# Binary-convolution tokens, diagonal softmax attention and a leaf-sorted tree feed-forward

A Trainium2 kernel in raw Bass, and a series of changes to it. Each change is traced through the code, then its result is given.

The kernel treats B = 4 batches of N = 748 tokens in NU = 16 head-pair units, with semaphores placed by hand. In each unit PE writes 12 score tiles into three PSUM tensors `S`, the Vector engine takes their maxima, the Scalar engine applies the exponentials, Pool forms the low halves of queries and keys and their product, and Sync stages the score operands. The PSUM tensor `U` carries everything else in the unit loop one unit at a time: `fill` waits on `s_ue` until the earlier units are emptied, and `s_uf` announces each fill. While later units run, the batch already scored goes through weight broadcast, output projection, second normalisation, tree routing and ranking, spread over the four phases `ph`. At the end Pool scatters the rows sorted by leaf, Sync loads them back into `xs`, and the leaf outputs are scattered to `out`.

## The inputs

The reference program's inputs, by name, type and shape:

~~~text
x: float32 [4, 750, 128]
L0_tok_kernel: float32 [3, 128, 64]
L0_tok_bias: float32 [64]
L0_tok_beta: float32 [64]
L0_tok_moving_mean: float32 [64]
L0_tok_moving_var: float32 [64]
L0_attn_Wqkv: float32 [64, 1536]
L0_attn_bqkv: float32 [1536]
L0_attn_W0: float32 [512, 64]
L0_attn_b0: float32 [64]
L0_ffn_w1s: float32 [255, 64]
L0_ffn_b1s: float32 [255]
L0_ffn_w2s: float32 [255, 64, 64]
L0_ffn_b2s: float32 [255, 64]
~~~

## The kernel

This version passes the check below. Parts that the changes do not touch are left out, as marked.

~~~python
from contextlib import ExitStack
import numpy as np
import concourse.bass as bass
from concourse import mybir
B, NIN, CIN = 4, 750, 128
TAPS, D = 3, 64
N = NIN - TAPS + 1
H = 8
NPAIR = H // 2
DEPTH = 8
NODES = 2 ** DEPTH - 1
LEAVES = 2 ** (DEPTH - 1)
P = 128
NT = -(-N // P)
START = [min(t * P, N - P) for t in range(NT)]
DUP = NT * P - N
TT = B * NT
XP = 125
XB = NIN // XP
T = B * N
NP3 = 250
QN = 3 * NP3
PAD = QN + 2
XW = T + 2
G = 32
OVG = 96
STAT = LEAVES * G
SLOTS = STAT + OVG * G
ST_TILES, OV_TILES = STAT // P, OVG * G // P
F_TILES = ST_TILES + OV_TILES
C_ONE, C_W, C_H, C_ID = D, D + 1, D + 1 + DEPTH, 2 * D + 1 + DEPTH
RW = C_ID + 1
BIG = 1 << 20
LN_EPS, BN_EPS = 1e-5, 1e-3
PT = [0, 128, 160, 168]
PENT = 170
OVCOL = 3
def tower(nc, x, k_tok, bias, beta, mean, var, Wqkv, bqkv, W0, b0, w1s, b1s, w2s, b2s, rows, out, dbg):
    f32, f16, bf16, i32, u32 = (mybir.dt.float32, mybir.dt.float16, mybir.dt.bfloat16,
                                mybir.dt.int32, mybir.dt.uint32)
    ALU = mybir.AluOpType
    ACT = mybir.ActivationFunctionType
    X = mybir.AxisListType.X
    ctx = ExitStack()
    with ctx:
        def sb(name, shape, dt=f32):
            return ctx.enter_context(nc.sbuf_tensor(name, shape, dt))
        def sem(name):
            return ctx.enter_context(nc.semaphore(name))
# ... lines 50 to 56 left out
        xhT = sb("xhT", [P, XW], f16)
        wq = sb("wq", [P, 2, 3 * H * D], f16)
        q32 = sb("q32", [P, 2, PAD])
        k32 = sb("k32", [P, 2, PAD])
        qk = sb("qk", [P, NT * P])
        vT = sb("vT", [P, 8, PAD])
        avT = sb("avT", [P, NPAIR, NT * P])
        xrow = sb("xrow", [P, TT, RW])
        xT2 = sb("xT2", [D + 1, NT * P])
        lm = sb("lm", [P, 2, NT, 256])
        L, M = lm[:, 0], lm[:, 1]
        ML = sb("ML", [P, NT, 256])
        gt = sb("gt", [P, NT, LEAVES])
        m7 = sb("m7", [P, TT, LEAVES], bf16)
        run = sb("run", [P, NT + 1, LEAVES], bf16)
        xin = lm[0:XP].rearrange("p a t n -> p (a t n)")[:, 0:B * XB * CIN].rearrange(
            "p (j c) -> p j c", c=CIN)
        sgn = avT[0:XP].rearrange("p j n -> p (j n)")[:, 0:B * XB * CIN // 2].bitcast(bf16).rearrange(
            "p (j c) -> p j c", c=CIN)
        wst = vT[:].rearrange("p j n -> p (j n)")[:, 0:3 * H * D]
        xT = ML[:].rearrange("p t n -> p (t n)")[:, 0:NIN].bitcast(bf16).rearrange("p (r n) -> p r n", r=2)
        cent = sb("cent", [P, NT, D])
        sq = sb("sq", [P, NT, D])
        xhl = sb("xhl", [P, NT, 2, D], f16)
        kk = sb("kk", [P, TAPS, D])
# ... lines 82 to 123 left out
        NX = 4
        xs = vT[:].rearrange("p j n -> p (j n)")[:, 0:NX * 4 * RW].rearrange("p (r t c) -> p r t c", r=NX, t=4)
        ZW = DEPTH * D + 32
# ... lines 127 to 130 left out
        NO = 8
        yo = lm[:].rearrange("p a t n -> p (a t n)")[:, 0:NO * D].rearrange("p (r c) -> p r c", r=NO)
        ysd = lm[:].rearrange("p a t n -> p (a t n)")[:, NO * D:]
        S = [ctx.enter_context(nc.psum_tensor(f"S{i}", [P, 1024], f32)) for i in range(3)]
        U = ctx.enter_context(nc.psum_tensor("U", [P, 1024], f32))
        U_D = 1000
# ... lines 137 to 139 left out
        (s_sgn, s_xtp, s_xtc, s_cv, s_h, s_sum, s_rs, s_xn, s_hi, s_xhl, s_xhp, s_xhT, s_wq, s_bn, s_kq, s_w1p,
         s_w1c, s_hb) = [sem(n) for n in (
            "signs", "x_blocks_T", "x_blocks_copied", "conv_done", "h_ready", "ln_sums", "ln_rstd", "ln_x",
            "x_hi", "x_lo", "xhat_T", "xhat_copied", "wq_split", "bn_ready", "kq_ready", "w1_T", "w1_copied",
            "h_plus_b0")]
        (s_uf, s_ue, s_score, s_max, s_exp, s_qc, s_kc, s_lo, s_prod, s_av) = [sem(n) for n in (
            "unit_filled", "unit_emptied", "scores", "maxima", "exps", "qk_hi_q", "qk_hi_k", "qk_lo", "qk_prod",
            "av_ready")]
        s_xin = [sem(f"x_in{b}") for b in range(B)]
        s_xsr = [sem(f"rows_in{r}") for r in range(NX)]
        s_outr = [sem(f"out_written{r}") for r in range(NO)]
        s_st = [sem(f"stacks_in{r}") for r in range(3)]
        (s_ex1, s_ex2, s_at, s_h2, s_c2, s_ss2, s_xh2, s_ml, s_lg, s_m7, s_rk, s_gelu) = [sem(n) for n in (
            "diag_shifted", "diag_exp", "at_ready", "h2_ready", "ln2_squares", "ln2_sumsq", "xhat2_ready",
            "masked_logits", "path_logits", "leaf_masks", "ranks", "gelu_done")]
        (s_cnt, s_og, s_pre, s_ind, s_lam, s_goff, s_slot, s_abs, s_ovb) = [sem(n) for n in (
            "leaf_counts", "leaf_groups", "group_prefix", "group_index", "group_leaf", "group_offsets", "slots",
            "abs_logits", "ovb")]
        (s_z, s_zp, s_zc, s_y, s_yo) = [sem(n) for n in (
            "z_ready", "z_T", "zT_copied", "y_ready", "rows_out")]
        s_bz = sem("btab_margins")
        vs, ps_, as_ = sem("vector_step"), sem("pool_step"), sem("scalar_step")
        def chain(engine, s):
            n = [0]
            def link(ins):
                n[0] += 1
                ins.then_inc(s, 1)
                engine.wait_ge(s, n[0])
            return link
        def extras(u):
            b, ph = u // NPAIR - 1, u % NPAIR
            if b < 0:
                return []
            return [[("bc", b, 0), ("bc", b, 1), ("bc", b, 2)], [("bc", b, 3), ("o", b, 0)],
                    [("t", b, 0), ("l", b, 0), ("l", b, 1)], [None, None, ("r", b, 0)]][ph]
        NU = B * NPAIR
        AHEAD = 2
# ... lines 177 to 184 left out
        def diag_unit(w):
            return unit_no[("v", w + 1, 0) if w + 1 < NU else ("d", w, 0)]
        block = ctx.enter_context(nc.Block())
        @block.sync
        def _(sp):
            xv = x.rearrange("b (j p) c -> p (b j) c", p=XP)
            for b in range(B):
                sp.dma_start(xin[:, b * XB:(b + 1) * XB, :], xv[:, b * XB:(b + 1) * XB, :]).then_inc(s_xin[b], 16)
                if b == 0:
                    sp.dma_start(kk[:], k_tok.rearrange("t c o -> c t o")).then_inc(s_par, 16)
                    for n, v in enumerate((bias, beta, mean, var, b0)):
                        sp.dma_start(par[:, n, :], v.partition_broadcast(P)).then_inc(s_par, 16)
            sp.dma_start(wst[0:D, :], Wqkv).then_inc(s_w, 16)
            sp.dma_start(wst[D:P, :], Wqkv).then_inc(s_w, 16)
            for a in range(2):
                sp.dma_start(bqn[a * D:(a + 1) * D], bqkv.rearrange("(g d h) -> d g h", g=3, d=D)).then_inc(s_bq, 16)
            w0v = W0.rearrange("(d j a) o -> a d j o", j=NPAIR, a=2)
            for a in range(2):
                sp.dma_start(w0p[a * D:(a + 1) * D, :, :], w0v[a]).then_inc(s_w0, 16)
            sp.dma_start(w1n[:, 0, :], w1s[0:P, :]).then_inc(s_w1, 16)
            sp.dma_start(w1n[0:NODES - P, 1, :], w1s[P:NODES, :]).then_inc(s_w1, 16)
            sp.dma_start(w1T[D:D + 1, 0:NODES], b1s.unsqueeze(0)).then_inc(s_b1, 16)
            sp.wait_ge(s_id, 1)
            sp.dma_start(rows.rearrange("(t p) c -> p t c", p=P),
                         xrow[:, 0:1, :].to_broadcast([P, F_TILES, RW])).then_inc(s_fill, 16)
            tv = wtab[:].rearrange("p (e o) -> p e o", o=D)
            wv = w2s.rearrange("n d o -> d n o")
            for i, lv in enumerate((6, 4, 2, 0)):
                n = 2 ** lv
                dst = tv[0:D, PT[i]:PT[i] + 2 * n, :].rearrange("p (e r) o -> p e r o", r=2)
                for r in range(2):
                    sp.dma_start(dst[:, :, r, :], wv[:, n - 1:2 * n - 1, :]).then_inc(s_tab, 16)
                sp.dma_start(tv[D:P, PT[i]:PT[i] + 2 * n, :], wv[:, 2 * n - 1:4 * n - 1, :]).then_inc(s_tab, 16)
            for w in range(NU):
                r, c = w % 3, w % 2
                sp.wait_ge(s_lo, 2 * w + 2)
                if w >= 3:
                    sp.wait_ge(s_score, 2 * NT * (w - 2))
                for a in range(2):
                    src = slice(a * D, (a + 1) * D)
                    for half_ in range(2):
                        dst = slice(half_ * D, (half_ + 1) * D)
                        sp.dma_start(qst[dst, r, a, 0:QN], hl[src, c, 0, half_, 0:QN]).then_inc(s_st[r], 16)
                        sp.dma_start(kst[dst, r, :, a, 0:QN], hl[src, c, 1, :, 0:QN]).then_inc(s_st[r], 16)
            sp.wait_ge(s_score, 2 * NT * NU)
            sp.wait_ge(s_bz, 1)
            bt = btab.rearrange("p (e o) -> p e o", o=D)
            for g in range(4):
                for lv in range(DEPTH):
                    n, rep = 2 ** lv, LEAVES // 2 ** lv
                    src = b2s[n - 1:2 * n - 1, :].rearrange("(a n) o -> a n o", a=1).unsqueeze(2)
                    dst = bt[g * 8 + lv:g * 8 + lv + 1, OVCOL - g:OVCOL - g + LEAVES, :].rearrange(
                        "p (n r) o -> p n r o", r=rep)
                    sp.dma_start(dst, src.to_broadcast([1, n, rep, D])).then_inc(s_btab, 16)
            rv = rows.rearrange("(t p) c -> p t c", p=P)
            sp.wait_ge(s_seg, 16 * TT)
            for k in range(F_TILES // 4):
                if k >= NX:
                    for t in range(4 * (k - NX), 4 * (k - NX) + 4):
                        sp.wait_ge(s_outr[t % NO], 16 * (t // NO + 1))
                sp.dma_start(xs[:, k % NX], rv[:, 4 * k:4 * k + 4, :]).then_inc(s_xsr[k % NX], 16)
            for r in range(NO):
                sp.wait_ge(s_outr[r], 16 * (F_TILES // NO))
            if dbg is not None:
                sp.dma_start(dbg, xrow[:].rearrange("p t c -> p (t c)")).then_inc(s_fill, 16)
                sp.wait_ge(s_fill, 32)
        @block.gpsimd
        def _(pool):
# ... lines 253 to 286 left out
            pool.sem_inc(s_id, 1)
            pool.wait_ge(s_par, 16 * 6)
            link(gp.tensor_scalar(bnA[:], par[:, 3, :], BN_EPS, 1.0, ALU.add, ALU.mult))
            link(gp.tensor_tensor(bnA[:], bnA[:], half[:], ALU.pow))
# ... lines 291 to 300 left out
            for b in range(B):
                bt = slice(b * NT, (b + 1) * NT)
                pool.wait_ge(s_sum, b + 1)
                link(gp.tensor_scalar(ln1[:, 2, :], ln1[:, 1, :], 1.0 / D, LN_EPS, ALU.mult, ALU.add))
                gp.tensor_tensor(ln1[:, 3, :], ln1[:, 2, :], half[:, 0:NT], ALU.pow).then_inc(s_rs, 1)
                pool.wait_ge(s_hi, b + 1)
                gp.tensor_tensor(xhl[:, :, 1, :], sq[:], xhl[:, :, 0, :], ALU.subtract).then_inc(s_xhl, 1)
                gp.tensor_tensor(xrow[:, bt, C_H:C_ID], xrow[:, bt, C_H:C_ID],
                                 par[:, 4:5, :].to_broadcast([P, NT, D]), ALU.add).then_inc(s_hb, 1)
            def qk_lo(w):
                c = w % 2
                for n, (src, s_c) in enumerate(((q32, s_qc), (k32, s_kc))):
                    pool.wait_ge(s_c, w + 1)
                    gp.tensor_tensor(hl[:, c, n, 1, 0:QN], src[:, c, 0:QN], hl[:, c, n, 0, 0:QN],
                                     ALU.subtract).then_inc(s_lo, 1)
                if w >= 1:
                    pool.wait_ge(s_uf, diag_unit(w - 1) + 1)
                gp.tensor_tensor(qk[:, 0:N], q32[:, c, 0:N], k32[:, c, 0:N], ALU.mult).then_inc(s_prod, 1)
            def ln2_squares(b):
                pool.wait_ge(s_h2, b + 1)
                bt = slice(b * NT, (b + 1) * NT)
                link(gp.tensor_scalar(ln2[:, 2, :], ln2[:, 0, :], -1.0 / D, 0.0, ALU.mult, ALU.add))
                link(gp.tensor_tensor(cent[:], xrow[:, bt, C_H:C_ID],
                                      ln2[:, 2, :].unsqueeze(2).to_broadcast([P, NT, D]), ALU.add))
                gp.tensor_tensor(sq[:], cent[:], cent[:], ALU.mult).then_inc(s_c2, 1)
            def ln2_x(b):
                pool.wait_ge(s_ss2, b + 1)
                bt = slice(b * NT, (b + 1) * NT)
                link(gp.tensor_scalar(ln2[:, 2, :], ln2[:, 1, :], 1.0 / D, LN_EPS, ALU.mult, ALU.add))
                link(gp.tensor_tensor(ln2[:, 3, :], ln2[:, 2, :], half[:, 0:NT], ALU.pow))
                gp.tensor_tensor(xrow[:, bt, 0:D], cent[:],
                                 ln2[:, 3, :].unsqueeze(2).to_broadcast([P, NT, D]), ALU.mult).then_inc(s_xh2, 1)
            def routing(b):
                pool.wait_ge(s_ue, unit_no[("l", b, 1)] + 1)
                if b >= 1:
                    pool.wait_ge(s_lg, b)
                link(gp.memset(M[:, :, 0:1], 1.0))
                link(gp.tensor_scalar(gt[:, :, 0:LEAVES - 1], L[:, :, 0:LEAVES - 1], 0.0, None, ALU.is_gt))
                for lv in range(DEPTH - 1):
                    n = 2 ** lv
                    par_ = M[:, :, n - 1:2 * n - 1]
                    kid = M[:, :, 2 * n - 1:4 * n - 1].rearrange("p t (n c) -> p t n c", c=2)
                    link(gp.tensor_tensor(kid[:, :, :, 1], par_, gt[:, :, n - 1:2 * n - 1], ALU.mult))
                    link(gp.tensor_tensor(kid[:, :, :, 0], par_, kid[:, :, :, 1], ALU.subtract))
                gp.tensor_tensor(ML[:, :, 0:NODES], M[:, :, 0:NODES], L[:, :, 0:NODES], ALU.mult).then_inc(s_ml, 1)
                t0 = b * NT
                link(gp.tensor_copy(m7[:, t0:t0 + NT, :], M[:, :, LEAVES - 1:NODES]))
                link(gp.tensor_scalar(m7[:, t0 + NT - 1, :], m7[:, t0 + NT - 1, :], valid[:, 0:1], None, ALU.mult))
                if b >= 1:
                    pool.wait_ge(s_rk, b)
                    link(gp.tensor_copy(run[:, 0, :], run[:, NT, :]))
                for j in range(NT):
                    ins = gp.tensor_tensor(run[:, j + 1, :], run[:, j, :], m7[:, t0 + j, :], ALU.add)
                    link(ins)
                pool.sem_inc(s_m7, 1)
            for w in range(AHEAD):
                qk_lo(w)
            for u in range(NU + NPAIR):
                b, ph = u // NPAIR - 1, u % NPAIR
                if u == NU:
                    pool.wait_ge(s_score, 2 * NT * NU)
                    gp.memset(btab[:, 0:OVCOL * D], 0.0)
                    gp.memset(btab[:, LEAVES * D:(LEAVES + OVCOL) * D], 0.0).then_inc(s_bz, 1)
                if b >= 0 and ph == 3:
                    routing(b)
                if u + AHEAD < NU:
                    qk_lo(u + AHEAD)
                if b >= 0 and ph == 1:
                    ln2_squares(b)
                    ln2_x(b)
            pool.wait_ge(s_slot, 1)
            pool.wait_ge(s_gelu, 1)
            for t in range(TT):
                gp.indirect_dma_start(rows, bass.IndirectOffsetOnAxis(slot[:, t:t + 1].bitcast(u32), 0),
                                      xrow[:, t, :], None, bounds_check=SLOTS - 1,
                                      oob_is_err=False).then_inc(s_seg, 16)
            outf = out.rearrange("b n o -> (b n) o")
            for k in range(F_TILES):
                pool.wait_ge(s_yo, k + 1)
                ids = xs[:, (k // 4) % NX, k % 4, C_ID:C_ID + 1]
                gp.indirect_dma_start(outf, bass.IndirectOffsetOnAxis(ids.bitcast(u32), 0), yo[:, k % NO, :], None,
                                      bounds_check=T - 1, oob_is_err=False).then_inc(s_outr[k % NO], 16)
        @block.tensor
        def _(pe):
# ... lines 385 to 390 left out
            def x_blocks(b):
                pe.wait_ge(s_sgn, b + 1)
                if b >= 2:
                    pe.wait_ge(s_xtc, b - 1)
                xp = S[0][:, 512 * (b % 2):512 * (b % 2) + 384].bitcast(bf16).rearrange("p (j n) -> p j n", j=XB)
                for j in range(XB):
                    last = nc.tensor.transpose(xp[:, j, 0:XP], sgn[:, b * XB + j, :], idb[0:XP, 0:XP])
                last.then_inc(s_xtp, 1)
            def conv(b):
                pe.wait_ge(s_xtc, b + 1)
                pe.wait_ge(s_kq, 1)
                if b >= 2:
                    pe.wait_ge(s_h, b - 1)
                for j in range(NT):
                    o = 512 * (b % 2) + j * D
                    for k in range(TAPS):
                        last = mm(S[1][:, o:o + D], xT[:, b % 2, START[j] + k:START[j] + k + P], kq[:, k, :],
                                  start=(k == 0), stop=(k == TAPS - 1))
                last.then_inc(s_cv, 1)
            def xhat_T(b):
                pe.wait_ge(s_xhl, b + 1)
                if b >= 2:
                    pe.wait_ge(s_xhT, b - 1)
                xp = S[2][:, 512 * (b % 2):512 * (b % 2) + 384].bitcast(f16)
                for j in range(NT):
                    last = nc.tensor.transpose(xp[:, j * P:(j + 1) * P], xhl[:, j].rearrange("p a d -> p (a d)"),
                                               idh[:])
                last.then_inc(s_xhp, 1)
# ... lines 419 to 425 left out
            def fill(unit):
                if unit_no[unit]:
                    pe.wait_ge(s_ue, unit_no[unit])
            def project(kind, w):
                b, j = divmod(w, NPAIR)
                fill((kind, w, 0))
                base = "qkv".index(kind) * T + b * N
                for s in range(3):
                    r0, g = divmod(base + s, 3)
                    for a in range(2):
                        last = mm(U[:, 256 * s:256 * s + NP3], wq[:, a, g * H * D + j * P:g * H * D + (j + 1) * P],
                                  xhT[:, r0:r0 + NP3], start=(a == 0), stop=(a == 1))
                if kind == "v" and w >= 1:
                    last = diagonal(w - 1)
                last.then_inc(s_uf, 1)
            def diagonal(w):
                pe.wait_ge(s_prod, w + 1)
                for t in range(NT):
                    last = mm(U[:, U_D + t:U_D + t + NT + 1:NT], qk[:, START[t]:START[t] + P], sel[:],
                              start=True, stop=True)
                return last
            def broadcast(b, j):
                if j == 0:
                    pe.wait_ge(s_at, b + 1)
                fill(("bc", b, j))
                for t in range(NT):
                    for a in range(2):
                        for hd in range(2):
                            i = hd * NT + t
                            last = mm(U[hd * D:(hd + 1) * D, t * P:(t + 1) * P],
                                      ath[:, a, j, i:i + 1].to_broadcast([P, D]), idh[:],
                                      start=(a == 0), stop=(a == 1))
                last.then_inc(s_uf, 1)
            def out_proj(b):
                if b == 0:
                    pe.wait_ge(s_w0, 32)
                pe.wait_ge(s_av, NPAIR * (b + 1))
                fill(("o", b, 0))
                for t in range(NT):
                    for j in range(NPAIR):
                        last = mm(U[:, t * D:(t + 1) * D], avT[:, j, t * P:(t + 1) * P], w0p[:, j, :],
                                  start=(j == 0), stop=(j == NPAIR - 1))
                last.then_inc(s_uf, 1)
            def x2_T(b):
                pe.wait_ge(s_xh2, b + 1)
                fill(("t", b, 0))
                for t in range(NT):
                    last = nc.tensor.transpose(U[0:D + 1, t * P:(t + 1) * P], xrow[:, b * NT + t, 0:D + 1], idf[:])
                last.then_inc(s_uf, 1)
            def logits(b, n):
                fill(("l", b, n))
                if n == 0:
                    pe.wait_ge(s_w1c, 1)
                    pe.wait_ge(s_b1, 16)
                for t in range(3):
                    last = mm(U[:, t * 256:(t + 1) * 256], xT2[:, (3 * n + t) * P:(3 * n + t + 1) * P], w1T[:],
                              start=True, stop=True)
                last.then_inc(s_uf, 1)
            def ranks(b):
                pe.wait_ge(s_m7, b + 1)
                fill(("r", b, 0))
                for t in range(NT):
                    mm(U[:, t * P:(t + 1) * P], tri[:], m7[:, b * NT + t, :], start=True, stop=False)
                    last = mm(U[:, t * P:(t + 1) * P], ones[:], run[:, t, :], start=False, stop=True)
                last.then_inc(s_uf, 1)
            def extra(u, n):
                es = extras(u)
                if n >= len(es) or es[n] is None:
                    return
                kind, b, k = es[n]
                if kind == "bc":
                    broadcast(b, k)
                elif kind == "o":
                    out_proj(b)
                elif kind == "t":
                    x2_T(b)
                elif kind == "l":
                    logits(b, k)
                else:
                    ranks(b)
            def scores(u, i):
                hd, t = divmod(i, NT)
                n = 2 * NT * u + i
                if i == 0:
                    pe.wait_ge(s_st[u % 3], 16 * 8 * (u // 3 + 1))
                if n >= 3:
                    pe.wait_ge(s_exp, n - 2)
                for a in range(2):
                    for c0, c1 in ((0, 512), (512, N)):
                        last = mm(S[n % 3][:, c0:c1], kst[:, u % 3, a, hd, START[t]:START[t] + P],
                                  qst[:, u % 3, hd, c0:c1], start=(a == 0), stop=(a == 1))
                last.then_inc(s_score, 1)
            pe.wait_ge(s_xhT, B)
            pe.wait_ge(s_wq, 1)
            pe.wait_ge(s_w1c, 1)
            for w in range(AHEAD):
                for kind in "qkv":
                    project(kind, w)
            for u in range(NU + NPAIR):
                for i in range(2 * NT):
                    if u < NU:
                        scores(u, i)
                    if i in (1, 3, 5) and u + AHEAD < NU:
                        project("qkv"[i // 2], u + AHEAD)
                    if i == 5 and u + AHEAD == NU:
                        fill(("d", NU - 1, 0))
                        diagonal(NU - 1).then_inc(s_uf, 1)
                    if i in (7, 9, 11):
                        extra(u, (i - 7) // 2)
            pe.wait_ge(s_m7, B)
            pe.wait_ge(s_ue, len(units))
            mm(U[:, 0:1], run[:, NT, :], ones[:, 0:1], start=True, stop=True).then_inc(s_cnt, 1)
            pe.wait_ge(s_og, 1)
            mm(U[:, 128:256], og[:].to_broadcast([P, P]), tri[:], start=True, stop=True)
            mm(U[:, 256:257], tri_i[:], og[:], start=True, stop=True).then_inc(s_pre, 1)
            pe.wait_ge(s_ind, 1)
            mm(U[0:1, 512:512 + OVG], ones[:, 0:1], ind[:], start=True, stop=True).then_inc(s_lam, 1)
            tv = wtab[:].rearrange("p (e o) -> p e o", o=D)
            pe.wait_ge(s_tab, 16 * 12)
            pe.wait_ge(s_btab, 16 * 32)
            def z_T(k):
                pe.wait_ge(s_z, k + 1)
                if k >= 2:
                    pe.wait_ge(s_zc, k - 1)
                zp = S[0][:, 512 * (k % 2):512 * (k % 2) + 512]
                ep = S[1][0:32, 512 * (k % 2):512 * (k % 2) + P]
                for i in range(4):
                    nc.tensor.transpose(zp[:, i * P:(i + 1) * P], z[:, k % 2, i * P:(i + 1) * P], idf[:])
                nc.tensor.transpose(ep, z[:, k % 2, 512:ZW], idf[:]).then_inc(s_zp, 1)
# ... lines 555 to 589 left out
        def _(act):
# ... lines 591 to 595 left out
            def x_copy(b):
                act.wait_ge(s_xtp, b + 1)
                if b >= 2:
                    act.wait_ge(s_cv, b - 1)
                xp = S[0][:, 512 * (b % 2):512 * (b % 2) + 384].bitcast(bf16).rearrange("p (j n) -> p j n", j=XB)
                sc_.copy(xT[:, b % 2, :].rearrange("p (j n) -> p j n", j=XB), xp[:, :, 0:XP]).then_inc(s_xtc, 1)
# ... lines 602 to 614 left out
            def diag_copy(w):
                b, j = divmod(w, NPAIR)
                if b >= 2 and j == 0:
                    act.wait_ge(s_ex1, b - 1)
                return sc_.copy(dg[:, b % 2, j, :], U[:, U_D:U_D + 2 * NT])
            def qkv_out(kind, w):
                b, j = divmod(w, NPAIR)
                if w == 0:
                    act.wait_ge(s_bn, 2)
                act.wait_ge(s_uf, unit_no[(kind, w, 0)] + 1)
                if kind != "v" and w >= 2:
                    act.wait_ge(s_prod, w - 1)
                if kind == "v" and w >= 8:
                    act.wait_ge(s_av, w - 7)
                dst = {"q": q32[:, w % 2, 0:QN], "k": k32[:, w % 2, 0:QN], "v": vT[:, w % 8, 0:QN]}[kind]
                base = "qkv".index(kind) * T + b * N
                for s in range(3):
                    g = (base + s) % 3
                    bv = (bq8 if kind == "q" else bq)[:, g * NPAIR + j:g * NPAIR + j + 1]
                    last = sc_.activation(dst.rearrange("p (n s) -> p n s", s=3)[:, :, s],
                                          U[:, 256 * s:256 * s + NP3], ACT.Identity, bias=bv,
                                          scale=D ** -0.5 if kind == "q" else 1.0)
                if kind == "v" and w >= 1:
                    last = diag_copy(w - 1)
                last.then_inc(s_ue, 1)
            def exps(u, i):
                n = 2 * NT * u + i
                b, j = divmod(u, NPAIR)
                act.wait_ge(s_max, n + 1)
                if i == 0 and j == 0 and b >= 2:
                    act.wait_ge(s_at, b - 1)
                sc_.activation(S[n % 3][:, 0:N], S[n % 3][:, 0:N], ACT.Exp, bias=nm[:, b % 2, j, i:i + 1],
                               accum_out=sm[:, b % 2, j, i:i + 1]).then_inc(s_exp, 1)
            def diag_exp(b):
                act.wait_ge(s_ex1, b + 1)
                sc_.activation(at[:, b % 2], at[:, b % 2], ACT.Exp).then_inc(s_ex2, 1)
            def extra(u, n):
                es = extras(u)
                if n >= len(es) or es[n] is None:
                    return
                kind, b, k = es[n]
                if kind == "t":
                    act.wait_ge(s_uf, unit_no[("t", b, 0)] + 1)
                    sc_.copy(xT2[:], U[0:D + 1, 0:NT * P]).then_inc(s_ue, 1)
                elif kind == "l":
                    act.wait_ge(s_uf, unit_no[("l", b, k)] + 1)
                    if b >= 1 and k == 0:
                        act.wait_ge(s_m7, b)
                    sc_.copy(L[:, 3 * k:3 * k + 3, :].rearrange("p t n -> p (t n)"),
                             U[:, 0:768]).then_inc(s_ue, 1)
            for w in range(AHEAD):
                for kind in "qkv":
                    qkv_out(kind, w)
            for u in range(NU + NPAIR):
                for i in range(2 * NT):
                    if u < NU:
                        exps(u, i)
                    if i in (0, 2, 4) and u + AHEAD < NU:
                        qkv_out("qkv"[i // 2], u + AHEAD)
                    if i == 4 and u + AHEAD == NU:
                        act.wait_ge(s_uf, unit_no[("d", NU - 1, 0)] + 1)
                        diag_copy(NU - 1).then_inc(s_ue, 1)
                    if i == 2 and u % NPAIR == 0 and u >= NPAIR:
                        diag_exp(u // NPAIR - 1)
                    if i in (6, 8, 10):
                        extra(u, (i - 6) // 2)
            act.wait_ge(s_abs, 1)
            sc_.activation(xrow[:, :, C_W:C_H], lg[:], ACT.Gelu).then_inc(s_gelu, 1)
            for k in range(F_TILES):
                act.wait_ge(s_zp, k + 1)
                if k >= 3:
                    act.wait_ge(s_y, k - 2)
                zp = S[0][:, 512 * (k % 2):512 * (k % 2) + 512]
                ep = S[1][0:32, 512 * (k % 2):512 * (k % 2) + P]
                sc_.copy(zT[:, k % 3, :], zp)
                sc_.copy(eT[:, k % 3, :], ep).then_inc(s_zc, 1)
        @block.vector
        def _(dve):
            v = nc.vector
            link = chain(dve, vs)
            def signs(b):
                dve.wait_ge(s_xin[b], 16)
                v.tensor_scalar(sgn[:, b * XB:(b + 1) * XB, :], xin[:, b * XB:(b + 1) * XB, :], 0.0, 0.5,
                                ALU.is_ge, ALU.subtract).then_inc(s_sgn, 1)
# ... lines 699 to 702 left out
            for b in range(B):
# ... lines 704 to 711 left out
                if b == 0:
                    dve.wait_ge(s_fill, 16)
                v.tensor_tensor(hv, cv, bnA[:].unsqueeze(1).to_broadcast([P, NT, D]), ALU.mult).then_inc(s_h, 1)
                dve.wait_ge(s_h, b + 1)
                link(v.tensor_tensor(hv, hv, bnC[:].unsqueeze(1).to_broadcast([P, NT, D]), ALU.add))
# ... lines 717 to 726 left out
                if b == 0:
# ... lines 728 to 741 left out
                    v.tensor_scalar(bq8[:], bq[:], D ** -0.5, None, ALU.mult).then_inc(s_bn, 1)
            def hi_cast(kind, w):
                n = "qk".index(kind)
                dve.wait_ge(s_ue, unit_no[(kind, w, 0)] + 1)
                if w >= 2:
                    dve.wait_ge(s_st[(w - 2) % 3], 16 * 8 * ((w - 2) // 3 + 1))
                v.tensor_copy(hl[:, w % 2, n, 0, 0:QN], (q32, k32)[n][:, w % 2, 0:QN]).then_inc((s_qc, s_kc)[n], 1)
            def maxima(u, i):
                n = 2 * NT * u + i
                b, j = divmod(u, NPAIR)
                dve.wait_ge(s_score, n + 1)
                v.tensor_reduce(nm[:, b % 2, j, i:i + 1], S[n % 3][:, 0:N], X, ALU.max, negate=True).then_inc(s_max, 1)
            def diag_weights(b):
                dve.wait_ge(s_exp, 2 * NT * NPAIR * (b + 1))
                dve.wait_ge(s_ue, diag_unit(NPAIR * b + NPAIR - 1) + 1)
                v.reciprocal(sm[:, b % 2], sm[:, b % 2])
                v.tensor_tensor(at[:, b % 2], dg[:, b % 2], nm[:, b % 2], ALU.add).then_inc(s_ex1, 1)
            def diag_scale(b):
                dve.wait_ge(s_ex2, b + 1)
                link(v.tensor_tensor(at[:, b % 2], at[:, b % 2], sm[:, b % 2], ALU.mult))
                if b >= 1:
                    dve.wait_ge(s_uf, unit_no[("bc", b - 1, NPAIR - 1)] + 1)
                link(v.tensor_copy(ath[:, 0], at[:, b % 2]))
                v.tensor_tensor(ath[:, 1], at[:, b % 2], ath[:, 0], ALU.subtract).then_inc(s_at, 1)
            def extra(u, n):
                es = extras(u)
                if n >= len(es) or es[n] is None:
                    return
                kind, b, k = es[n]
                bt = slice(b * NT, (b + 1) * NT)
                if kind == "bc":
                    dve.wait_ge(s_uf, unit_no[("bc", b, k)] + 1)
                    if b >= 1 and k == 0:
                        dve.wait_ge(s_uf, unit_no[("o", b - 1, 0)] + 1)
                    c = START[-1]
                    e = (NT - 1) * P
                    vt = vT[:, (NPAIR * b + k) % 8, :]
                    v.tensor_tensor(avT[:, k, 0:e], vt[:, 0:e], U[:, 0:e], ALU.mult)
                    v.tensor_tensor(avT[:, k, e:], vt[:, c:N], U[:, e:NT * P], ALU.mult).then_inc(s_av, 1)
                    dve.wait_ge(s_av, NPAIR * b + k + 1)
                    dve.sem_inc(s_ue, 1)
                elif kind == "o":
                    dve.wait_ge(s_uf, unit_no[("o", b, 0)] + 1)
                    dve.wait_ge(s_hb, b + 1)
                    hv = xrow[:, bt, C_H:C_ID]
                    v.tensor_tensor(hv, U[:, 0:NT * D].rearrange("p (t d) -> p t d", t=NT), hv,
                                    ALU.add).then_inc(s_ue, 1)
                    dve.wait_ge(s_ue, unit_no[("o", b, 0)] + 1)
                    v.tensor_reduce(ln2[:, 0, :], hv, X, ALU.add).then_inc(s_h2, 1)
                elif kind == "r":
                    dve.wait_ge(s_uf, unit_no[("r", b, 0)] + 1)
                    rm = ML[:, :, 0:LEAVES]
                    v.tensor_tensor(rm, U[:, 0:NT * P].rearrange("p (t n) -> p t n", t=NT), m7[:, bt, :],
                                    ALU.mult).then_inc(s_ue, 1)
                    dve.wait_ge(s_ue, unit_no[("r", b, 0)] + 1)
                    v.tensor_reduce(rank[:, bt], rm, X, ALU.add).then_inc(s_rk, 1)
            def ln2_sumsq(b):
                dve.wait_ge(s_c2, b + 1)
                v.tensor_reduce(ln2[:, 1, :], sq[:], X, ALU.add).then_inc(s_ss2, 1)
            def path_logits(b):
                dve.wait_ge(s_ml, b + 1)
                for lv in range(DEPTH):
                    n = 2 ** lv
                    last = v.tensor_reduce(lg[:, b * NT:(b + 1) * NT, lv], ML[:, :, n - 1:2 * n - 1], X, ALU.add)
                last.then_inc(s_lg, 1)
                dve.wait_ge(s_lg, b + 1)
            for w in range(AHEAD):
                hi_cast("q", w)
                hi_cast("k", w)
            for u in range(NU + NPAIR):
                b, ph = u // NPAIR - 1, u % NPAIR
                for i in range(2 * NT):
                    if u < NU:
                        maxima(u, i)
                    if b >= 0 and ph == 0 and i == 1:
                        diag_weights(b)
                    if b >= 0 and ph == 0 and i == 4:
                        diag_scale(b)
                    if i in (3, 5) and u + AHEAD < NU:
                        hi_cast("qk"[(i - 3) // 2], u + AHEAD)
                    if i in (6, 8, 10):
                        if b >= 0 and ph == 3 and i == 10:
                            path_logits(b)
                        extra(u, (i - 6) // 2)
                    if b >= 0 and ph == 1 and i == 11:
                        ln2_sumsq(b)
            lgb = sq[:].rearrange("p t d -> p (t d)")[:, 0:TT * (DEPTH - 1)].rearrange("p (t l) -> p t l", t=TT)
            dve.wait_ge(s_lg, B)
            dve.wait_ge(s_ss2, B)
            link(v.tensor_scalar(lgb, lg[:, :, 0:DEPTH - 1], 0.0, None, ALU.is_gt))
            link(v.tensor_tensor(lgb, lgb, pw2[:].unsqueeze(1).to_broadcast([P, TT, DEPTH - 1]), ALU.mult))
            link(v.tensor_reduce(leaf[:], lgb, X, ALU.add))
            v.scalar_tensor_tensor(lg[:], lg[:], -1.0, lg[:], ALU.mult, ALU.max).then_inc(s_abs, 1)
            dve.wait_ge(s_cnt, 1)
            link(v.tensor_scalar(ogi[:, 0:1], U[:, 0:1], -1.0, float(G - 1), ALU.add, ALU.max))
            link(v.tensor_scalar(ogi[:, 1:2], ogi[:, 0:1], 5, None, ALU.arith_shift_right))
            v.tensor_copy(og[:], ogi[:, 1:2]).then_inc(s_og, 1)
            dve.wait_ge(s_pre, 1)
# ... lines 840 to 863 left out
            def make_z(k):
# ... lines 865 to 873 left out
                v.tensor_tensor(z[:, k % 2, DEPTH * D:ZW].rearrange("p (g l) -> p g l", g=4),
                                wk.unsqueeze(1).to_broadcast([P, 4, DEPTH]),
                                gmask[:].unsqueeze(2).to_broadcast([P, 4, DEPTH]), ALU.mult).then_inc(s_z, 1)
            make_z(0)
            for k in range(F_TILES):
# ... lines 879 to 893 left out
_INS = ["x", "L0_tok_kernel", "L0_tok_bias", "L0_tok_beta", "L0_tok_moving_mean", "L0_tok_moving_var",
        "L0_attn_Wqkv", "L0_attn_bqkv", "L0_attn_W0", "L0_attn_b0", "L0_ffn_w1s", "L0_ffn_b1s",
        "L0_ffn_w2s", "L0_ffn_b2s"]
def kernel(**inputs):
# ... lines 898 to 902 left out
    for name in _INS:
        a = np.ascontiguousarray(inputs[name])
        arrays[f"in_{name}"] = a
        args.append(nc.dram_tensor(f"in_{name}", a.shape, _mybir.dt.from_np(a.dtype), kind="ExternalInput").ap())
    rows = nc.dram_tensor("sorted_rows", (SLOTS, RW), _mybir.dt.float32).ap()
    out = nc.dram_tensor("out_0", (B, N, D), _mybir.dt.float32, kind="ExternalOutput").ap()
# ... lines 909 to 912 left out
~~~

## The check

Each version is built for the chip and then run in the instruction-level simulator with its race detector on. The run must end, and the outputs must be finite and agree with the reference within bounds. A version can fail by a data race (a PSUM bank conflict among them), a semaphore race, a deadlock, NaN or inf, wrong values, a read of memory that it has not written, or a refusal by the build. The simulator fills memory that was never written with NaN and refuses most reads of bytes that still belong to an earlier tile.

## Change 1, to the kernel above

~~~diff
--- before.py
+++ after.py
@@ -66,6 +66,8 @@
         lm = sb("lm", [P, 2, NT, 256])
         L, M = lm[:, 0], lm[:, 1]
         ML = sb("ML", [P, NT, 256])
+        axp = ML[:].rearrange("p t n -> p (t n)").bitcast(f16).rearrange(
+            "p (r a t h d) -> p r a t h d", r=2, a=2, t=NT, h=2)
         gt = sb("gt", [P, NT, LEAVES])
         m7 = sb("m7", [P, TT, LEAVES], bf16)
         run = sb("run", [P, NT + 1, LEAVES], bf16)
@@ -157,6 +159,7 @@
             "abs_logits", "ovb")]
         (s_z, s_zp, s_zc, s_y, s_yo) = [sem(n) for n in (
             "z_ready", "z_T", "zT_copied", "y_ready", "rows_out")]
+        s_axp = sem("weights_expanded")
         s_bz = sem("btab_margins")
         vs, ps_, as_ = sem("vector_step"), sem("pool_step"), sem("scalar_step")
         def chain(engine, s):
@@ -353,6 +356,17 @@
                     ins = gp.tensor_tensor(run[:, j + 1, :], run[:, j, :], m7[:, t0 + j, :], ALU.add)
                     link(ins)
                 pool.sem_inc(s_m7, 1)
+            def expand(b, j):
+                if j == 0:
+                    pool.wait_ge(s_at, b + 1)
+                    if b >= 1:
+                        pool.wait_ge(s_rk, b)
+                if j >= 2:
+                    pool.wait_ge(s_uf, unit_no[("bc", b, j - 2)] + 1)
+                for a in range(2):
+                    src = ath[:, a, j, :].rearrange("p (h t) -> p t h", h=2)
+                    last = gp.tensor_copy(axp[:, j % 2, a], src.unsqueeze(3).to_broadcast([P, NT, 2, D]))
+                last.then_inc(s_axp, 1)
             for w in range(AHEAD):
                 qk_lo(w)
             for u in range(NU + NPAIR):
@@ -363,8 +377,15 @@
                     gp.memset(btab[:, LEAVES * D:(LEAVES + OVCOL) * D], 0.0).then_inc(s_bz, 1)
                 if b >= 0 and ph == 3:
                     routing(b)
+                if b >= 0 and ph == 0:
+                    expand(b, 0)
+                    expand(b, 1)
+                if b >= 0 and ph == 1:
+                    expand(b, 3)
                 if u + AHEAD < NU:
                     qk_lo(u + AHEAD)
+                if b >= 0 and ph == 0:
+                    expand(b, 2)
                 if b >= 0 and ph == 1:
                     ln2_squares(b)
                     ln2_x(b)
@@ -445,8 +466,7 @@
                               start=True, stop=True)
                 return last
             def broadcast(b, j):
-                if j == 0:
-                    pe.wait_ge(s_at, b + 1)
+                pe.wait_ge(s_axp, NPAIR * b + j + 1)
                 fill(("bc", b, j))
                 for t in range(NT):
                     for a in range(2):
@@ -525,13 +545,13 @@
                 for i in range(2 * NT):
                     if u < NU:
                         scores(u, i)
-                    if i in (1, 3, 5) and u + AHEAD < NU:
+                    if i in (0, 2, 4) and u + AHEAD < NU:
                         project("qkv"[i // 2], u + AHEAD)
-                    if i == 5 and u + AHEAD == NU:
+                    if i == 4 and u + AHEAD == NU:
                         fill(("d", NU - 1, 0))
                         diagonal(NU - 1).then_inc(s_uf, 1)
-                    if i in (7, 9, 11):
-                        extra(u, (i - 7) // 2)
+                    if i in (6, 8, 10):
+                        extra(u, (i - 6) // 2)
             pe.wait_ge(s_m7, B)
             pe.wait_ge(s_ue, len(units))
             mm(U[:, 0:1], run[:, NT, :], ones[:, 0:1], start=True, stop=True).then_inc(s_cnt, 1)
@@ -669,15 +689,15 @@
                 for i in range(2 * NT):
                     if u < NU:
                         exps(u, i)
-                    if i in (0, 2, 4) and u + AHEAD < NU:
+                    if i in (1, 3, 5) and u + AHEAD < NU:
                         qkv_out("qkv"[i // 2], u + AHEAD)
-                    if i == 4 and u + AHEAD == NU:
+                    if i == 5 and u + AHEAD == NU:
                         act.wait_ge(s_uf, unit_no[("d", NU - 1, 0)] + 1)
                         diag_copy(NU - 1).then_inc(s_ue, 1)
-                    if i == 2 and u % NPAIR == 0 and u >= NPAIR:
+                    if i == 1 and u % NPAIR == 0 and u >= NPAIR:
                         diag_exp(u // NPAIR - 1)
-                    if i in (6, 8, 10):
-                        extra(u, (i - 6) // 2)
+                    if i in (7, 9, 11):
+                        extra(u, (i - 7) // 2)
             act.wait_ge(s_abs, 1)
             sc_.activation(xrow[:, :, C_W:C_H], lg[:], ACT.Gelu).then_inc(s_gelu, 1)
             for k in range(F_TILES):
@@ -760,7 +780,7 @@
                 dve.wait_ge(s_ex2, b + 1)
                 link(v.tensor_tensor(at[:, b % 2], at[:, b % 2], sm[:, b % 2], ALU.mult))
                 if b >= 1:
-                    dve.wait_ge(s_uf, unit_no[("bc", b - 1, NPAIR - 1)] + 1)
+                    dve.wait_ge(s_axp, NPAIR * b)
                 link(v.tensor_copy(ath[:, 0], at[:, b % 2]))
                 v.tensor_tensor(ath[:, 1], at[:, b % 2], ath[:, 0], ALU.subtract).then_inc(s_at, 1)
             def extra(u, n):
@@ -813,18 +833,18 @@
                 for i in range(2 * NT):
                     if u < NU:
                         maxima(u, i)
-                    if b >= 0 and ph == 0 and i == 1:
+                    if b >= 0 and ph == 0 and i == 0:
                         diag_weights(b)
-                    if b >= 0 and ph == 0 and i == 4:
+                    if b >= 0 and ph == 0 and i == 2:
                         diag_scale(b)
-                    if i in (3, 5) and u + AHEAD < NU:
-                        hi_cast("qk"[(i - 3) // 2], u + AHEAD)
-                    if i in (6, 8, 10):
-                        if b >= 0 and ph == 3 and i == 10:
+                    if i in (2, 4) and u + AHEAD < NU:
+                        hi_cast("qk"[i // 2 - 1], u + AHEAD)
+                    if i in (7, 9, 11):
+                        if b >= 0 and ph == 3 and i == 9:
                             path_logits(b)
-                        extra(u, (i - 6) // 2)
-                    if b >= 0 and ph == 1 and i == 11:
-                        ln2_sumsq(b)
+                        extra(u, (i - 7) // 2)
+                        if b >= 0 and ph == 1 and i == 11:
+                            ln2_sumsq(b)
             lgb = sq[:].rearrange("p t d -> p (t d)")[:, 0:TT * (DEPTH - 1)].rearrange("p (t l) -> p t l", t=TT)
             dve.wait_ge(s_lg, B)
             dve.wait_ge(s_ss2, B)
~~~

The change adds `axp`, a view of `ML`, has Pool fill it in `expand`, makes `broadcast` and `diag_scale` wait on `s_axp`, and shifts loop positions on three engines. Two things are to be checked: whether every `broadcast` read of `ath` ends before `diag_scale` rewrites it, and whether the new waits in `expand` and the shifted positions leave no cycle of waits among the engines.

For batch b-1, `broadcast` reads `ath` on PE at u = 4b (j = 0, 1, 2) and u = 4b+1 (j = 3), and `expand` reads it on Pool. `diag_scale(b)` runs at u = 4b+4 behind `dve.wait_ge(s_axp, NPAIR * b)`, which counts all four expansions of every earlier batch. For PE, DVE has already passed the "bc" wait on `s_uf` for k = 3 at u = 4b+1. That increment sits on the last matmul, and the Trainium skill's TensorE page says matmuls complete in program order. Both readers end before the rewrite. `expand(b, 0)` writes `ML` after `s_rk` reaches b, when DVE has read batch b-1's `rm`, and for b = 0 after `s_at`, which lies behind every conv's read of `xT`.

At ph 0, `expand(b, 0)` needs `s_rk` from u-1 and `s_at` from DVE's i = 2, which needs `diag_exp` at i = 1. It serves PE's i = 6. `qk_lo(u + AHEAD)` needs the v unit filled at i = 4. `expand(b, 2)` behind it needs the i = 6 broadcast and serves i = 10. `expand(b, 3)` needs i = 8 and serves i = 6 of u+1. Fills at 0, 2, 4 are emptied at 1, 3, 5, and extras at 6, 8, 10 are emptied at 7, 9, 11. `scores` needs exponentials three tiles back. Every wait points to an earlier position.

Verdict: it passes the check.

Result: the version passed the check.

## Change 2, on top of change 1

~~~diff
--- before.py
+++ after.py
@@ -470,11 +470,8 @@
                 fill(("bc", b, j))
                 for t in range(NT):
                     for a in range(2):
-                        for hd in range(2):
-                            i = hd * NT + t
-                            last = mm(U[hd * D:(hd + 1) * D, t * P:(t + 1) * P],
-                                      ath[:, a, j, i:i + 1].to_broadcast([P, D]), idh[:],
-                                      start=(a == 0), stop=(a == 1))
+                        last = mm(U[:, t * P:(t + 1) * P], axp[:, j % 2, a, t].rearrange("p h d -> p (h d)"),
+                                  idh[:], start=(a == 0), stop=(a == 1))
                 last.then_inc(s_uf, 1)
             def out_proj(b):
                 if b == 0:
~~~

The change makes `broadcast` multiply one 128-column slice of `axp` per tile and half, in place of two 64-column broadcasts of `ath`. Two things are to be checked: whether the `(h d)` columns of `axp` put each head's weight on the same partitions of `U` as before, and whether each `axp` slot stays intact in `ML` from its `expand` until `broadcast` has read it.

`expand` copies `ath[:, a, j, :]` rearranged as "p (h t) -> p t h", so `axp[:, j % 2, a, t]` holds element h·NT + t of `ath` at each of the 64 columns h·64 + d. As the stationary operand against `idh`, column h·64 + d becomes partition h·64 + d of `U`. The removed lines put element `i = hd * NT + t` on partitions `hd * D:(hd + 1) * D`. The placement is identical, and a = 0 starts and a = 1 closes each tile's group before the next t.

One slot is 2·6·2·64 = 1536 f16 elements, 3072 of the 6144 bytes of `ML` per partition. `broadcast` waits for `s_axp` at 4b+j+1, incremented by the a = 1 copy, which a Pool core starts only after its share of a = 0. For j = 2 and 3, `expand` waits for the broadcast j-2 that read the same slot. `routing(b)` writes `ML` after unit ("l", b, 1) is emptied, and PE fills that unit after all four broadcasts. DVE writes `rm` after the later unit "r". The next batch's `expand` waits on `s_rk`. Each slot survives until read.

Verdict: it passes the check.

Result: the version passed the check.

## Change 3, to the kernel above

~~~diff
--- before.py
+++ after.py
@@ -66,6 +66,8 @@
         lm = sb("lm", [P, 2, NT, 256])
         L, M = lm[:, 0], lm[:, 1]
         ML = sb("ML", [P, NT, 256])
+        axp = ML[:].rearrange("p t n -> p (t n)").bitcast(f16).rearrange(
+            "p (r a t h d) -> p r a t h d", r=2, a=2, t=NT, h=2)
         gt = sb("gt", [P, NT, LEAVES])
         m7 = sb("m7", [P, TT, LEAVES], bf16)
         run = sb("run", [P, NT + 1, LEAVES], bf16)
@@ -450,11 +452,8 @@
                 fill(("bc", b, j))
                 for t in range(NT):
                     for a in range(2):
-                        for hd in range(2):
-                            i = hd * NT + t
-                            last = mm(U[hd * D:(hd + 1) * D, t * P:(t + 1) * P],
-                                      ath[:, a, j, i:i + 1].to_broadcast([P, D]), idh[:],
-                                      start=(a == 0), stop=(a == 1))
+                        last = mm(U[:, t * P:(t + 1) * P], axp[:, j % 2, a, t].rearrange("p h d -> p (h d)"),
+                                  idh[:], start=(a == 0), stop=(a == 1))
                 last.then_inc(s_uf, 1)
             def out_proj(b):
                 if b == 0:
@@ -669,15 +668,15 @@
                 for i in range(2 * NT):
                     if u < NU:
                         exps(u, i)
-                    if i in (0, 2, 4) and u + AHEAD < NU:
+                    if i in (1, 3, 5) and u + AHEAD < NU:
                         qkv_out("qkv"[i // 2], u + AHEAD)
-                    if i == 4 and u + AHEAD == NU:
+                    if i == 5 and u + AHEAD == NU:
                         act.wait_ge(s_uf, unit_no[("d", NU - 1, 0)] + 1)
                         diag_copy(NU - 1).then_inc(s_ue, 1)
-                    if i == 2 and u % NPAIR == 0 and u >= NPAIR:
+                    if i == 1 and u % NPAIR == 0 and u >= NPAIR:
                         diag_exp(u // NPAIR - 1)
-                    if i in (6, 8, 10):
-                        extra(u, (i - 6) // 2)
+                    if i in (7, 9, 11):
+                        extra(u, (i - 7) // 2)
             act.wait_ge(s_abs, 1)
             sc_.activation(xrow[:, :, C_W:C_H], lg[:], ACT.Gelu).then_inc(s_gelu, 1)
             for k in range(F_TILES):
~~~

The change defines `axp` as a view of `ML`, makes `broadcast` read it in place of `ath`, and moves `qkv_out`, `diag_exp` and `extra` to other positions in the Scalar engine's loop. Two things are to be checked: whether the new Scalar order leaves no cycle of waits with the other engines, and whether `axp` holds the attention weights when `broadcast` reads it.

PE still fills q, k and v at i = 1, 3, 5 and extras at 7, 9, 11. Scalar now empties its units at those same i, after `exps(u, i)`, which needs `maxima(u, i)` and so `scores(u, i)`, issued by PE just before the fill. `scores` looks back only three exponentials. DVE runs `diag_weights` at 1, casts at 3 and 5, and `diag_scale` at 4, after Scalar's `diag_exp` at 1. DVE's extras at 6, 8, 10 wait for PE's 7, 9, 11, which need no maxima that DVE has yet to issue. The order holds no cycle.

`axp` appears only in its definition and as the operand in `broadcast`; the diff brings no instruction that writes through it. What lies there before batch 0's broadcasts is `xT`, written by `x_copy`: 2·750 = 1500 16-bit elements, 0 to 1499. `routing` and the "r" extra write `ML` only at ph 3. `broadcast(0, 0)` runs at ph 0 and reads offset a·768 + t·128. For a = 1, t = 5 that is elements 1408 to 1535, of which 1500 to 1535 were never written. The earlier tiles read signs as weights, a second fault, but a wrong value shows only in the final comparison. The read of `ML` stops first.

Verdict: it reads memory that it has not written, or goes out of bounds.

Result: the version read memory that it had not written, or went out of bounds.

~~~text
RuntimeError: Attempt to read data for sbuf tensor ML (id: 18) accessed memory that's partially uninitialized
~~~
